# A change to a kernel

A Trainium2 kernel in raw Bass. Each change is traced through the code before it is run; then its result is given, and at the end why.

## The inputs

From the reference program:

~~~python
kernel_name = 'mk_macaron_d2_jaxref_r8_ec32c8'
~~~

The reference program's inputs, by name, type and shape:

~~~text
L0_attn_x: float32 [16, 256, 128]
L0_attn_Wq: float32 [128, 128]
L0_attn_Wk: float32 [128, 128]
L0_attn_Wv: float32 [128, 128]
L0_attn_Wbeta: float32 [16, 128]
L0_attn_bbeta: float32 [16]
L0_attn_Wmix: float32 [16, 128]
L0_attn_bmix: float32 [16]
L0_attn_Wgate: float32 [8, 128]
L0_attn_bgate: float32 [8]
L0_attn_Wout: float32 [128, 128]
L0_attn_bout: float32 [128]
L0_attn_ln_g: float32 [128]
L0_attn_ln_b: float32 [128]
L0_ffn_CB: float32 [128, 128]
L0_ffn_SCB: float32 [128]
L0_ffn_bias: float32 [128]
L1_attn_Wk: float32 [128, 128]
L1_attn_bk: float32 [128]
L1_attn_gk: float32 [128]
L1_attn_betak: float32 [128]
L1_attn_Wq: float32 [128, 128]
L1_attn_bq: float32 [128]
L1_attn_gq: float32 [128]
L1_attn_betaq: float32 [128]
L1_attn_Wv: float32 [128, 128]
L1_attn_bv: float32 [128]
L1_attn_gv: float32 [128]
L1_attn_betav: float32 [128]
L1_ffn_Wq: float32 [128, 128]
L1_ffn_bq: float32 [128]
L1_ffn_Wk: float32 [128, 128]
L1_ffn_bk: float32 [128]
L1_ffn_Wv: float32 [128, 128]
L1_ffn_bv: float32 [128]
L1_ffn_Wo: float32 [128, 128]
L1_ffn_bo: float32 [128]
L1_ffn_router_w: float32 [128, 1]
L1_ffn_router_b: float32 [1]
L1_ffn_W1: float32 [4, 128, 512]
L1_ffn_b1: float32 [4, 512]
L1_ffn_W2: float32 [4, 512, 128]
L1_ffn_b2: float32 [4, 128]
L1_ffn_ln1_g: float32 [128]
L1_ffn_ln1_b: float32 [128]
L1_ffn_ln2_g: float32 [128]
L1_ffn_ln2_b: float32 [128]
~~~

## The kernel

This version passes the check below. Parts that the changes do not touch are left out, as marked.

~~~python
from contextlib import ExitStack
import numpy as np
import concourse.bass as bass
from concourse import mybir
ALU = mybir.AluOpType
ACT = mybir.ActivationFunctionType
AX_X = mybir.AxisListType.X
F32 = mybir.dt.float32
BF16 = mybir.dt.bfloat16
I32 = mybir.dt.int32
P = 128
SEQS, T = 16, 256
TILES = SEQS * T // P
TP = 4
N = TP * P
# ... lines 16 to 34 left out
PACK = {}
# ... lines 36 to 43 left out
def need(engine, sem, value):
    if not isinstance(value, int) or value > 0:
        engine.wait_ge(sem, value)
# ... lines 47 to 55 left out
def over(ap, shape):
    return ap.to_broadcast(shape)
def program(nc, x, pack, rows, w1, w2, out):
    with ExitStack() as ctx:
# ... lines 60 to 63 left out
        bank = [ctx.enter_context(nc.psum_tensor(f"bank{i}", [P, 512], F32)) for i in range(8)]
# ... lines 65 to 75 left out
        mv = sb("mv", [P, TP, 2])
        ve = sb("ve", [P, TP])
        rs = sb("rs", [P, TP])
# ... lines 79 to 90 left out
        def wt(name):
            a, n = PACK[name]
            return W[:, a:a + n]
# ... lines 94 to 97 left out
        with ExitStack() as early:
# ... lines 99 to 103 left out
            I0 = sb("I0", [P, 512], scope=early)
            I1 = sb("I1", [P, 512], scope=early)
            Y0 = [sb(f"Y0_{i}", [P, TP, P], scope=early) for i in range(2)]
            YR0 = sb("YR0", [P, TP, P], scope=early)
            YT0 = sb("YT0", [P, N], scope=early)
            ex = sb("ex", [P, 2, N], scope=early)
            re = sb("re", [P, 2, N], scope=early)
            qf = sb("qf", [P, N], scope=early)
            kT = [sb(f"kT{i}", [P, N], scope=early) for i in range(2)]
# ... lines 113 to 120 left out
            E0 = sb("E0", [P, TP, 40], scope=early)
            E1 = sb("E1", [P, TP, 40], scope=early)
# ... lines 123 to 126 left out
            DD0 = [sb(f"DD0_{i}", [P, 1024], scope=early) for i in range(2)]
            DD1 = [sb(f"DD1_{i}", [P, 512], scope=early) for i in range(2)]
            SS = [sb(f"SS{i}", [P, 768], scope=early) for i in range(2)]
            A0 = [sb(f"A0_{i}", [P, 4, T], scope=early) for i in range(2)]
# ... lines 131 to 192 left out
        class F:
            link = sem("ffn_link")
            var = sem("ffn_var")
            rstd = sem("ffn_rstd")
            norm = sem("ffn_norm")
# ... lines 198 to 201 left out
        class L:
# ... lines 203 to 205 left out
            link_post = sem("lin_link_post")
            link_out = sem("lin_link_out")
            var = sem("lin_var")
            rstd = sem("lin_rstd")
            norm = sem("lin_norm")
            turned = sem("lin_turned")
            copied = sem("lin_copied")
            qk = sem("lin_qk")
            exp4 = sem("lin_exp4")
# ... lines 215 to 219 left out
            e0 = sem("lin_e0")
            e1 = sem("lin_e1")
            qf = sem("lin_qf")
            qx = sem("lin_qx")
            stk = sem("lin_stk")
            yr = sem("lin_yr")
            bc = sem("lin_bc")
            bcused = sem("lin_bcused")
            s = sem("lin_s")
            scopied = sem("lin_scopied")
            a0 = sem("lin_a0")
            a1 = sem("lin_a1")
            av = sem("lin_av")
# ... lines 233 to 245 left out
        class A:
# ... lines 247 to 254 left out
            rstd = sem("heads_rstd")
            norm = sem("heads_norm")
# ... lines 257 to 291 left out
            yr = sem("heads_yr")
# ... lines 293 to 298 left out
        class E:
# ... lines 300 to 310 left out
            rstd = sem("exp_rstd")
            norm = sem("exp_norm")
            g = sem("exp_g")
            b = sem("exp_b")
        class V:
# ... lines 316 to 318 left out
            rstd = sem("attn_rstd")
            norm = sem("attn_norm")
# ... lines 321 to 336 left out
            av = sem("attn_av")
# ... lines 338 to 344 left out
        def token_stats(dve, src, st_, mv_, ve_, link, var_sem):
# ... lines 346 to 352 left out
            dve.tensor_scalar(ve_[:, :], mv_[:, :, 1], LN_EPS, None, ALU.add).then_inc(var_sem, 1)
        def token_norm(dve, src, dst, mv_, rs_):
            for t in range(TP):
                last = dve.tensor_scalar(dst(t), src(t), mv_[:, t, 0:1], rs_[:, t:t + 1], ALU.subtract, ALU.mult)
            return last
# ... lines 358 to 389 left out
        def _(sp):
# ... lines 391 to 401 left out
            def experts(run, xp):
# ... lines 403 to 418 left out
                def step(n, par, pre, mx, att, post, exp, fin):
                    other = 1 - par
# ... lines 421 to 464 left out
        def _(pool):
# ... lines 466 to 468 left out
            def ffn(run, xp):
                def step(n, par, pre, mid, main):
                    if pre:
                        power(F.var, F.rstd, n + (8 * run + 3), ve, rs)
                    if mid:
                        need(pool, x_done, n + (8 * xp - 6))
                        need(pool, x_done, n + 8 * xp)
                        pool.tensor_tensor(XB[1 - par][:, :, :], X[:, bass.ds((n + 1) * TP, TP), :], row4("qbias"),
                                           ALU.add).then_inc(F.xb, 1)
                short_steps(pool, step)
            def linear(run, xp):
                def step(n, par, pre, main, post):
                    if pre:
                        power(L.var, L.rstd, n + 2, ve, rs)
                    for i in range(8):
                        if post and i == 6:
                            power(L.var2, L.rstd2, n, ve2, rs2)
                        if post and i == 7:
                            need(pool, L.hn, n)
                            pool.tensor_tensor(HG[:, :, :], HN[:, :, :], row4("lng"), ALU.mult).then_inc(L.hg, 1)
                            need(pool, L.hg, n)
                            pool.tensor_tensor(HG[:, :, :], HG[:, :, :], row4("lnb"), ALU.add).then_inc(L.xd, 1)
                        if main:
# ... lines 492 to 496 left out
                            pool.tensor_tensor(A0[i % 2][:, 2:4, :],
                                               DD0[i % 2][:, 512:1024].rearrange("p (j t) -> p j t", j=2),
                                               over(s, [P, 2, T]), ALU.mult).then_inc(L.a1, 1)
# ... lines 500 to 502 left out
                            pool.tensor_tensor(A1[i % 2][:, :, :].rearrange("p (h j) t -> p h j t", h=2),
                                               DD1[i % 2][:, :].rearrange("p (h j t) -> p h j t", h=2, j=2),
                                               over(s, [P, 2, 2, P]), ALU.mult).then_inc(L.a1, 1)
                    if main:
                        need(pool, L.norm, n + 1)
                        need(pool, L.hr, n)
                        pool.tensor_tensor(YR0[:, :, :], Y0[par][:, :, :], row4("bout"), ALU.add).then_inc(L.yr, 1)
                pool.wait_ge(rest_loaded, 16 * REST)
                linear_steps(pool, step)
            def experts(run, xp):
                g8 = 8 * run
                def step(n, par, pre, mx, att, post, exp, fin):
# ... lines 515 to 517 left out
                    if mx:
# ... lines 519 to 521 left out
                        pool.tensor_tensor(V1[par][:, :, :, 0:D1],
                                           VS[:, :, :].rearrange("p t (h d) -> p t h d", h=H1), bv,
                                           ALU.add).then_inc(A.vcopied, 1)
# ... lines 525 to 538 left out
                    if fin:
                        need(pool, E.norm, c - 3)
                        pool.tensor_tensor(EG[:, :, :], EN[:, :, :], row4("ln2g"), ALU.mult).then_inc(E.g, 1)
                        need(pool, E.g, c - 3)
                        pool.tensor_tensor(EG[:, :, :], EG[:, :, :], row4("ln2b"), ALU.add).then_inc(E.b, 1)
                    if post:
                        need(pool, A.zn, c - 1)
                        pool.tensor_tensor(ZG[:, :, :], ZN[:, :, :], row4("ln1g"), ALU.mult).then_inc(A.zg, 1)
                        need(pool, A.zg, c - 1)
                        need(pool, E.acc, c * 4 - 15)
                        pool.tensor_tensor(XS[par][:, :, :], ZG[:, :, :], row4("ln1b"), ALU.add).then_inc(A.x1, 1)
                    if mx:
                        need(pool, A.norm, c + 1)
                        need(pool, A.z, c - 1)
                        pool.tensor_tensor(YR1[par][:, :, :], Y1[par][:, :, :], row4("bo"), ALU.add).then_inc(A.yr, 1)
# ... lines 554 to 564 left out
            def attn(run, xp):
                def rows3(name):
                    k = ROW[name]
                    return over(R[:, k:k + 3, :].rearrange("p (o k) c -> p o (k c)", o=1), [P, TP, 3 * P])
                def step(n, par, pre, mid, main):
                    other = 1 - par
                    if pre:
                        power(V.var, V.rstd, n + 3, ve, rs)
                    if mid:
                        need(pool, V.norm12, n + 2)
                        w = KQV[other][:, :, :, :].rearrange("p t k c -> p t (k c)")
                        pool.tensor_tensor(w, w, rows3("agk"), ALU.mult).then_inc(V.g, 1)
                        need(pool, V.g, n + 2)
                        pool.tensor_tensor(w, w, rows3("aek"), ALU.add).then_inc(V.kqv, 1)
                        need(pool, V.norm, n + 2)
                        need(pool, x_done, n + 8 * xp)
                        pool.tensor_tensor(YX[other][:, :, :], YV[other][:, :, :], X[:, bass.ds((n + 1) * TP, TP), :],
                                           ALU.add).then_inc(V.yx, 1)
# ... lines 583 to 597 left out
        def _(act):
            def ffn(run, xp):
                def step(n, par, pre, mid, main):
                    if mid:
                        need(act, F.turned, n + (8 * run + 2))
                        act.activation(FYT[1 - par][:, :], bank[1 - par][:, :], ACT.Copy).then_inc(F.copied, 1)
                short_steps(act, step)
            def linear(run, xp):
                hmask = wt("hmask")
# ... lines 607 to 612 stand in the diff
                            ss = SS[(i + 1) % 2]
                            need(act, L.s, n * 16 + (2 * i + 3))
                            act.activation(ss[:, 0:512], bank[2][:, :], ACT.Copy).then_inc(L.scopied, 1)
                            need(act, L.s, n * 16 + (2 * i + 4))
                            act.activation(ss[:, 512:768], bank[3][:, 0:T], ACT.Copy).then_inc(L.scopied, 1)
                        if (i == 0 and post) or (i == 4 and main):
                            done = n * 2 + i // 4 - 1
                            need(act, L.av, done * 4 + 4)
# ... lines 621 to 626 left out
                        if pre and i == 2:
                            need(act, L.turned, n + 2)
                            need(act, L.vmg, n + 1)
                            act.activation(YT0[:, :], bank[6][:, :], ACT.Copy).then_inc(L.copied, 1)
# ... lines 631 to 647 stand in the diff
                        if pre and i == 6:
                            need(act, L.bT, n + 2)
                            bt = bank[7][:, :].rearrange("p (b t) -> p b t", b=2)
                            act.activation(STK[other][:, :, 1:T], bt[:, :, 1:T], ACT.Copy).then_inc(L.stk, 1)
                            act.activation(STK[other][:, :, T + 1:T + P], bt[:, :, P + 1:T],
                                           ACT.Copy).then_inc(L.stk, 1)
                linear_steps(act, step)
            def experts(run, xp):
                g8 = 8 * run
                def relu(p, e, k):
# ... lines 658 to 661 left out
                    act.activation(HB[e % 2][:, k, :], bank[5][:, :], ACT.Relu,
                                   bias=W[:, b0:b0 + 1]).then_inc(E.relu, 1)
                def step(n, par, pre, mx, att, post, exp, fin):
# ... lines 665 to 673 left out
                    for i in range(SLOTS_H):
# ... lines 675 to 678 left out
                        if att:
# ... lines 680 to 682 left out
                            act.activation(PB[i % 4][:, :, :], bank[i % 2][:, :].rearrange("p (k t) -> p k t", k=2),
                                           ACT.Exp).then_inc(A.e, 1)
                        if pre and i == 11:
                            need(act, A.k, c + 2)
                            need(act, A.parts, c * 2 + 2)
                            act.activation(qk32[1][:, :], bank[6][:, :], ACT.Identity,
                                           bias=wt("bk")[:, 0:1]).then_inc(A.kev, 1)
# ... lines 690 to 706 left out
            def attn(run, xp):
                def step(n, par, pre, mid, main):
# ... lines 709 to 712 left out
                    if main:
# ... lines 714 to 730 left out
        def _(pe):
            ident = wt("ident")
            def ffn(run, xp):
                def step(n, par, pre, mid, main):
                    if main:
                        need(pe, F.copied, n + (8 * run + 1))
                        need(pe, x_done, n + (8 * xp - 1))
                        for t in range(TP):
                            last = pe.matmul(bank[2 + par][:, t * P:(t + 1) * P], FYT[par][:, t * P:(t + 1) * P],
                                             wt("cbt"), start=True, stop=True)
                        last.then_inc(F.mm, 1)
                    if mid:
                        need(pe, F.norm, n + (8 * run + 2))
# ... lines 744 to 747 left out
            def linear(run, xp):
                vm0 = PACK["vmg"][0]
                def sums(j, seq, par, s):
                    b = s // 4
                    s %= 4
                    need(pe, L.a0, j + 1)
                    need(pe, L.a1, j * 2 + 2)
                    if s % 2 == 0:
                        need(pe, L.ocopied, seq * 2 + (s // 2 - 1))
                    for c in range(4):
                        o = bank[4 + s // 2][32 * c:32 * c + 32, (s % 2) * T:(s % 2) * T + T]
                        v = VG[par]
                        pe.matmul(o, v[:, 2 * b, 2 * s + c // 2, :], A0[s % 2][:, c, :], start=True, stop=False)
                        last = pe.matmul(o[:, P:T], v[:, 2 * b + 1, 2 * s + c // 2, :], A1[s % 2][:, c, :],
                                         start=False, stop=True)
                    last.then_inc(L.av, 1)
                def decays(n, i, par, c):
                    b, s = i // 4, i % 4
                    need(pe, L.bcused, n * 24 + (3 * i + c - 1))
# ... lines 767 to 772 left out
                    last.then_inc(L.bc, 1)
                def scores(n, i, par, u):
                    b, s = i // 4, i % 4
                    need(pe, L.scopied, n * 16 + (2 * i + u - 1))
                    q = QX[par][:, b, 2 * s:2 * s + 2, :]
                    k = b * T + u * P
                    pe.matmul(bank[2 + u][:, 0:(T if u else 2 * T)], kT[par][:, k:k + P], q[:, :, P:T] if u else q,
                              start=True, stop=True).then_inc(L.s, 1)
                def turn_sums(n, main, b):
                    for t in (2 * b, 2 * b + 1):
# ... lines 783 to 785 left out
                        elif main:
# ... lines 787 to 794 left out
                def step(n, par, pre, main, post):
                    other = 1 - par
                    for i in range(8):
                        j = n * 8 + i
                        after = (n, i + 1, par) if i < 7 else (n + 1, 0, other)
                        after = after if (pre if i == 7 else main) else None
                        if post and i == 0:
                            turn_sums(n, main, 0)
                        if main:
                            decays(n, i, par, 2)
                        if after:
# ... lines 806 to 811 stand in the diff
                        if (i == 0 and post) or (i > 0 and main):
                            if i == 1:
                                need(pe, L.v_used, n + 1)
                            sums(j - 1, n * 2 + ((i - 1) // 4), par if i else other, (i - 1) % 8)
                        if after:
                            decays(*after, 1)
                        if post and i == 1:
                            turn_sums(n, main, 1)
                        if pre and i == 2:
                            need(pe, L.norm, n + 2)
                            need(pe, L.v_used, n + 1)
                            need(pe, L.ptused, n * 4 - 1)
                            for t in range(TP):
                                last = pe.transpose(bank[6][:, t * P:(t + 1) * P], Y0[other][:, t, :], ident)
# ... lines 826 to 828 left out
                            for t in range(TP):
                                last = pe.transpose(bank[7][:, t * P:(t + 1) * P], YO[:, t, :], ident)
                            last.then_inc(L.yoT, 1)
                        if pre and i == 3:
# ... lines 833 to 856 stand in the diff
                            for t in range(TP):
                                last = pe.transpose(bank[7][:, t * P:(t + 1) * P], BT[:, t, :], ident)
                            last.then_inc(L.bT, 1)
                            for t in range(TP):
                                last = pe.matmul(bank[6][:, t * P:(t + 1) * P], YT0[:, t * P:(t + 1) * P],
# ... lines 862 to 864 left out
            def experts(run, xp):
# ... lines 866 to 883 left out
                def weigh(q, par, seq, b, s):
                    need(pe, A.e, q + 1)
                    if s % 8 == 0:
                        need(pe, A.ocopied, seq * 2 + s // 8)
                    o = bank[4][32 * (s % 4):32 * (s % 4) + 32, (s // 4 % 2) * T:(s // 4 % 2) * T + T]
                    for kt in range(2):
                        last = pe.matmul(o, V1[par][:, 2 * b + kt, s, :], PB[s % 4][:, kt, :],
                                         start=(kt == 0), stop=(kt == 1))
                    last.then_inc(A.pv, 1)
# ... lines 893 to 907 left out
                def step(n, par, pre, mx, att, post, exp, fin):
                    c = n + g8
                    other = 1 - par
                    def upto(lag):
                        return n + (1 - lag + g8) if not isinstance(n, int) else min(max(n - lag + 1, 0), PAIRS) + g8
                    for i in range(SLOTS_H):
# ... lines 914 to 971 left out
                        if pre and i == 8:
# ... lines 973 to 975 left out
                            pe.matmul(bank[6][:, :], wt("q1"), YT1[:, :], start=True, stop=True).then_inc(A.q, 1)
# ... lines 977 to 980 left out
                        if pre and i == 10:
# ... lines 982 to 984 left out
                            pe.matmul(bank[6][:, :], wt("k1"), YT1[:, :], start=True, stop=True).then_inc(A.k, 1)
# ... lines 986 to 1013 left out
            def attn(run, xp):
                def step(n, par, pre, mid, main):
                    other = 1 - par
# ... lines 1017 to 1024 left out
                    if pre:
# ... lines 1026 to 1030 left out
                        a0 = PACK["kqv"][0]
                        for t in range(TP):
                            need(pe, V.biased, n * 4 + (t + 7))
                            pe.matmul(bank[1 + t % 2][:, 0:3 * P], YVT[:, t * P:(t + 1) * P], W[:, a0:a0 + 3 * P],
                                      start=True, stop=True).then_inc(V.proj, 1)
                    if main:
# ... lines 1037 to 1048 left out
                        last.then_inc(V.av, 1)
                    if mid:
                        need(pe, V.kqv, n + 2)
                        for h in range(2):
                            for t in range(TP):
                                last = pe.transpose(bank[3 + h][:, t * P:(t + 1) * P], KQV[other][:, t, h, :], ident)
# ... lines 1055 to 1061 left out
        def _(dve):
            def xs(n):
                return lambda t: X[:, bass.ds(n * TP + t, 1), :].rearrange("p o c -> p (o c)")
            def ffn(run, xp):
                def step(n, par, pre, mid, main):
                    if mid:
                        need(dve, F.rstd, n + (8 * run + 2))
                        token_norm(dve, xs(n + 1), lambda t: FY[1 - par][:, t, :], mv, rs).then_inc(F.norm, 1)
                    if pre:
                        link = Link(dve, F.link, n + (8 * run + 2), 2)
                        need(dve, x_done, n + (8 * xp - 5))
                        need(dve, F.norm, n + (8 * run + 2))
                        token_stats(dve, xs(n + 2), st, mv, ve, link, F.var)
                        link.close()
                    if main:
                        need(dve, F.mm, n + (8 * run + 1))
                        need(dve, F.xb, n + (8 * run + 1))
                        dve.tensor_tensor(X[:, bass.ds(n * TP, TP), :], tiles(2 + par), XB[par][:, :, :],
                                          ALU.add).then_inc(x_done, 1)
                short_steps(dve, step)
            def linear(run, xp):
                def finish_tiles(link, n, b, other):
                    ps = [bank[6 + u][:, :].rearrange("p (h e) -> p h e", e=32) for u in range(2)]
                    for u in range(2):
                        need(dve, L.pt, n * 4 + (2 * b + u - 3))
                        last = dve.tensor_scalar(den[:, u, :], ps[u][:, :, D0], DEN_EPS, None, ALU.add)
                    link(last)
                    link(dve.reciprocal(rec[:, :, :], den[:, :, :]))
                    link(dve.tensor_tensor(rw0[:, :, :], rec[:, :, :], WM[other][:, 2 * b:2 * b + 2, :], ALU.mult))
                    for u in range(2):
                        dve.tensor_tensor(PR[:, u, :, :], ps[u][:, :, 0:D0],
                                          over(rw0[:, u, :].unsqueeze(2), [P, HJ, D0]),
                                          ALU.mult).then_inc(L.ptused, 1)
                    need(dve, L.ptused, n * 4 + (2 * b - 2))
# ... lines 1096 to 1118 stand in the diff
                        link_ln, link_beta = Link(dve, L.link_ln, n + 1, 2), Link(dve, L.link_beta, n + 1, 7)
                        link_gate = Link(dve, L.link_gate, n + 1, 4)
                    if post:
                        link_post, link_out = Link(dve, L.link_post, n - 1, 6), Link(dve, L.link_out, n - 1, 2)
                    for i in range(8):
# ... lines 1124 to 1137 stand in the diff
                            link_gate(dve.tensor_tensor(MG[:, :, :],
                                                        bank[7][:, 0:TP * 40].rearrange("p (t c) -> p t c", t=TP),
                                                        over(R[:, r:r + 1, 0:40], [P, TP, 40]), ALU.add))
                            mix = MG[:, :, 0:HJ].rearrange("p t (h j) -> p t h j", j=J0)
                            link_gate(dve.tensor_tensor(mx[:, :, :], mix[:, :, :, 0], mix[:, :, :, 1], ALU.max))
                            dve.tensor_tensor(E0[:, :, 0:HJ].rearrange("p t (h j) -> p t h j", j=J0), mix,
# ... lines 1144 to 1157 stand in the diff
                            dve.tensor_tensor(SD[:, :, 0:H0], e[:, :, :, 0], e[:, :, :, 1], ALU.add)
                            link_gate(dve.tensor_scalar(SD[:, :, H0:32], E1[:, :, HJ:40], 1.0, None, ALU.add))
                            link_gate(dve.reciprocal(RD[:, :, :], SD[:, :, :]))
                            dve.tensor_tensor(WM[other][:, :, :].rearrange("p t (h j) -> p t h j", j=J0), e,
                                              over(RD[:, :, 0:H0].unsqueeze(3), [P, TP, H0, J0]), ALU.mult)
                            r = ROW["decay"]
                            link_beta(dve.tensor_tensor(bE[:, :, :], RD[:, :, HJ:32],
                                                        over(R[:, r:r + 1, 0:HJ], [P, TP, HJ]), ALU.mult))
# ... lines 1166 to 1171 stand in the diff
                            link_beta(dve.tensor_copy(part[2][:, :, :], bE[:, :, :]))
                            for k, c in enumerate(BETA_ROWS):
                                last = dve.tensor_copy(BT[:, :, c:c + HJ], part[k][:, :, :])
                            last.then_inc(L.bt, 1)
                            link_beta.close()
                        if post and i == 5:
                            need(dve, L.wo, n)
                            need(dve, L.yr, n)
                            dve.tensor_tensor(HR[:, :, :], tiles(6), YR0[:, :, :], ALU.add).then_inc(L.hr, 1)
                            need(dve, L.hr, n)
                            token_stats(dve, lambda t: HR[:, t, :], st2, mv2, ve2, link_out, L.var2)
                        if post and i == 6:
                            need(dve, L.rstd2, n)
                            token_norm(dve, lambda t: HR[:, t, :], lambda t: HN[:, t, :], mv2, rs2).then_inc(L.hn, 1)
                        if pre and i == 7:
                            need(dve, L.vmg, n + 2)
                            dve.tensor_tensor(VG[other][:, :, :, 0:D0],
                                              tiles(6).rearrange("p t (h e) -> p t h e", e=D0),
# ... lines 1190 to 1195 stand in the diff
                        link_post.close()
                        link_out.close()
                        need(dve, L.xd, n)
                        at = bass.ds((n - 1) * TP, TP)
                        dve.tensor_tensor(X[:, at, :], X[:, at, :], HG[:, :, :], ALU.add).then_inc(x_done, 1)
                dve.wait_ge(rest_loaded, 16 * REST)
                for name in ("ln2g", "ln2b"):
                    last = dve.tensor_scalar(row(name), row(name), 0.5, None, ALU.mult)
                last.then_inc(halved, 1)
                linear_steps(dve, step)
            def experts(run, xp):
# ... lines 1207 to 1216 left out
                def take(n, e):
# ... lines 1218 to 1220 left out
                    dve.tensor_tensor(YB[:, :, :], tiles(7), row4(f"b2_{e}"), ALU.add).then_inc(E.yused, 1)
                def gather(n, par, e):
                    c = n + g8
                    need(dve, E.yused, c * 4 + (e + 1))
                    if e == 0:
                        need(dve, E.mask, c + 1)
                        need(dve, E.norm, c)
                    for t in range(TP):
                        last = dve.scalar_tensor_tensor(out=AC[:, t, :], in0=YB[:, t, :],
                                                        scalar=MK[par][:, e, t:t + 1],
                                                        in1=(AC if e else XS[par])[:, t, :], op0=ALU.mult,
                                                        op1=ALU.add)
# ... lines 1233 to 1237 left out
                def moments(st_, mv_, ve_, link, var_sem):
# ... lines 1239 to 1242 left out
                    dve.tensor_scalar(ve_[:, :], mv_[:, :, 1], LN_EPS, None, ALU.add).then_inc(var_sem, 1)
                def scale(src, dst, mv_, rs_, tt):
                    for t in tt:
                        last = dve.tensor_scalar(dst(t), src(t), mv_[:, t, 0:1], rs_[:, t:t + 1], ALU.subtract,
                                                 ALU.mult)
                    return last
                def masks(n, par, acc):
# ... lines 1250 to 1253 left out
                    link(dve.tensor_tensor(KP[:, :, :], XS[par][:, :, :], row4("rw"), ALU.mult))
                    link(dve.tensor_reduce(key[0][:, :], KP[:, :, :], AX_X, ALU.add))
                    link(dve.tensor_scalar(key[0][:, :], key[0][:, :], row("rb")[:, 0:1], None, ALU.add))
# ... lines 1257 to 1267 left out
                def step(n, par, pre, mx, att, post, exp, fin):
                    c = n + g8
                    other = 1 - par
# ... lines 1271 to 1276 left out
                    def divide(t):
# ... lines 1278 to 1280 left out
                        dve.tensor_tensor(AN[:, t, :].rearrange("p (h e) -> p h e", e=D1), ps[:, :, 0:D1],
                                          over(rec1[:, t, :].unsqueeze(2), [P, H1, D1]),
                                          ALU.mult).then_inc(A.norm1, 1)
                    def y(t):
                        return Y1[other][:, t, :]
                    for i in range(SLOTS_H):
# ... lines 1287 to 1303 left out
                        if pre and i == 9:
                            need(dve, A.q, c + 2)
                            need(dve, A.r1, c * 2 + 2)
                            dve.tensor_scalar(qk32[0][:, :], bank[6][:, :], wt("bq")[:, 0:1], SCALE, ALU.add,
                                              ALU.mult).then_inc(A.qev, 1)
# ... lines 1309 to 1312 left out
                        if pre and i == 4:
                            scale(xs(n + 1), y, mv, rs, (2, 3)).then_inc(A.norm, 1)
# ... lines 1315 to 1325 left out
                        if post and i == 14:
                            need(dve, A.wo, c - 1)
                            need(dve, A.yr, c - 1)
                            dve.tensor_tensor(Z[:, :, :], tiles(6), YR1[par][:, :, :], ALU.add).then_inc(A.z, 1)
# ... lines 1330 to 1352 left out
                        if fin and i == 15:
                            need(dve, E.rstd, c - 3)
                            scale(lambda t: AC[:, t, :], lambda t: EN[:, t, :], mv3, rs3,
                                  range(TP)).then_inc(E.norm, 1)
# ... lines 1357 to 1362 left out
                        if fin and i == 25:
                            need(dve, E.b, c - 3)
                            at = bass.ds((n - 4) * TP, TP)
                            dve.tensor_tensor(X[:, at, :], X[:, at, :], EG[:, :, :], ALU.add).then_inc(x_done, 1)
# ... lines 1367 to 1373 left out
            def attn(run, xp):
                def step(n, par, pre, mid, main):
                    other = 1 - par
# ... lines 1377 to 1387 left out
                    if pre:
                        need(dve, V.rstd, n + 3)
                        need(dve, V.yx, n + 1)
                        token_norm(dve, xs(n + 2), lambda t: YV[par][:, t, :], mv, rs).then_inc(V.norm, 1)
# ... lines 1392 to 1397 left out
                    if pre:
                        k = ROW["abk"]
                        need(dve, V.norm12, n + 2)
                        for t in range(TP):
                            need(dve, V.proj, n * 4 + (t + 9))
                            dve.tensor_tensor(RAW[:, t, :, :].rearrange("p k c -> p (k c)"), bank[1 + t % 2][:, 0:3 * P],
                                              R[:, k:k + 3, :].rearrange("p k c -> p (k c)"),
                                              ALU.add).then_inc(V.biased, 1)
# ... lines 1406 to 1416 left out
                        dve.scalar_tensor_tensor(out=ve12[:, :], in0=dif12[:, :], scalar=0.25, in1=var12[:, :],
                                                 op0=ALU.mult, op1=ALU.add).then_inc(V.var12, 1)
# ... lines 1419 to 1448 left out
            dve.tensor_copy(rs[:, :], I1[:, 0:TP]).then_inc(setup_done, 1)
            dve.wait_ge(x_loaded, 16 * PAIRS)
            dve.tensor_copy(rs2[:, :], I1[:, 0:TP]).then_inc(x_done, 8)
# ... lines 1452 to 1505 left out
~~~

## The check

Each version is built for the chip and then run in the instruction-level simulator with its race detector on. The run must end, and the outputs must be finite and agree with the reference within bounds. A version can fail by a data race, a semaphore race, a deadlock, NaN or inf, wrong values, a read of memory that it has not written, or a refusal by the build. The simulator fills memory that was never written with NaN and refuses most reads of bytes that still belong to an earlier tile.

## Change 1, to the kernel above

~~~diff
--- before.py
+++ after.py
@@ -607,6 +607,9 @@
                 def step(n, par, pre, main, post):
                     other = 1 - par
                     for i in range(8):
+                        if pre and i == 4:
+                            need(act, L.e0, n + 2)
+                            act.activation(E1[:, :, :], E0[:, :, :], ACT.Exp).then_inc(L.e1, 1)
                         if (main, pre)[i == 7]:
                             need(act, L.a0, n * 8 + i)
                             need(act, L.a1, n * 16 + 2 * i)
@@ -631,17 +634,14 @@
                         if post and i == 2:
                             need(act, L.yoT, n)
                             act.activation(YOT[:, :], bank[7][:, :], ACT.Copy).then_inc(L.yoc, 1)
-                        if pre and i == 3:
-                            need(act, L.qf, n + 1)
-                            for h, b in ((0, 7), (1, 6)):
-                                need(act, L.qk, n * 2 + (3 + h))
-                                act.activation(ex[:, h, :], bank[b][:, :], ACT.Exp).then_inc(L.exp4, 1)
-                                act.activation(re[:, h, :], bank[b][:, :], ACT.Relu).then_inc(L.exp4, 1)
-                        if pre and i == 4:
-                            need(act, L.e0, n + 2)
-                            act.activation(E1[:, :, :], E0[:, :, :], ACT.Exp).then_inc(L.e1, 1)
+                        if pre and i in (3, 4):
+                            h, b = ((0, 6), (1, 7))[i - 3]
+                            need(act, L.qf, n * 2 + 2)
+                            need(act, L.qk, n * 2 + (3 + h))
+                            act.activation(ex[:, h, :], bank[b][:, :], ACT.Exp).then_inc(L.exp4, 1)
+                            act.activation(re[:, h, :], bank[b][:, :], ACT.Relu).then_inc(L.exp4, 1)
                         if pre and i in (5, 6):
-                            need(act, L.qf, n + 2)
+                            need(act, L.qf, n * 2 + 3)
                             for h in range(4 * (i - 5), 4 * (i - 5) + 4):
                                 act.activation(QX[other][:, :, h, :], qf[:, :].rearrange("p (b t) -> p b t", b=2),
                                                ACT.Copy, scale=hmask[:, h:h + 1]).then_inc(L.qx, 1)
@@ -806,6 +806,7 @@
                             if i == 7:
                                 need(pe, L.qx, n * 8 + 16)
                                 need(pe, L.stk, n * 2 + 4)
+                                need(pe, L.qf, n * 2 + 4)
                             scores(*after, 0)
                             decays(*after, 0)
                             scores(*after, 1)
@@ -833,24 +834,24 @@
                             need(pe, L.copied, n + 2)
                             need(pe, L.yoc, n)
                             need(pe, L.ptused, n * 4)
-                            pe.matmul(bank[7][:, :], wt("q0"), YT0[:, :], start=True, stop=True).then_inc(L.qk, 1)
-                            pe.matmul(bank[6][:, :], wt("k0"), YT0[:, :], start=True, stop=True).then_inc(L.qk, 1)
-                            need(pe, L.exp4, n * 4 + 6)
                             for t in range(TP):
                                 last = pe.matmul(bank[7][:, 40 * t:40 * t + 40], YT0[:, t * P:(t + 1) * P],
                                                  W[:, vm0 + P:vm0 + 168], start=True, stop=True)
                             last.then_inc(L.mg, 1)
+                            pe.matmul(bank[6][:, :], wt("q0"), YT0[:, :], start=True, stop=True).then_inc(L.qk, 1)
+                        if pre and i == 4:
+                            need(pe, L.e0, n + 2)
+                            pe.matmul(bank[7][:, :], wt("k0"), YT0[:, :], start=True, stop=True).then_inc(L.qk, 1)
                         if post and i == 4:
                             if pre:
-                                need(pe, L.exp4, n * 4 + 8)
+                                need(pe, L.exp4, n * 4 + 6)
                             need(pe, L.yoc, n)
                             for t in range(TP):
                                 last = pe.matmul(bank[6][:, t * P:(t + 1) * P], YOT[:, t * P:(t + 1) * P],
                                                  wt("out0"), start=True, stop=True)
                             last.then_inc(L.wo, 1)
                         if pre and i == 6:
-                            if not post:
-                                need(pe, L.exp4, n * 4 + 8)
+                            need(pe, L.exp4, n * 4 + 8)
                             need(pe, L.hr, n)
                             need(pe, L.e0, n + 2)
                             need(pe, L.bt, n + 2)
@@ -1096,23 +1097,23 @@
                     pr = PR[:, :, :, :].rearrange("p u (h j) e -> p (u h) j e", j=J0)
                     dve.tensor_tensor(YO[:, 2 * b:2 * b + 2, :].rearrange("p u (h e) -> p (u h) e", e=D0),
                                       pr[:, :, 0, :], pr[:, :, 1, :], ALU.add).then_inc(L.yo, 1)
-                def slot(n, i):
+                def scan(n, i, c):
                     j = n * 8 + i
-                    need(dve, L.a0, j - 1)
-                    need(dve, L.a1, j * 2 - 2)
-                    for c in range(3):
-                        if c == 2:
-                            need(dve, L.bcused, j * 3 + 1)
-                            need(dve, L.scopied, j * 2 + 1)
-                            need(dve, L.av, j - 1)
-                            s = SS[i % 2][:, 0:256].rearrange("p (o t) -> p o t", o=1)
-                            dve.tensor_tensor(A0[i % 2][:, 0:2, :],
-                                              DD0[i % 2][:, 0:512].rearrange("p (j t) -> p j t", j=2),
-                                              over(s, [P, 2, T]), ALU.mult).then_inc(L.a0, 1)
-                        need(dve, L.bc, j * 3 + (c + 1))
-                        dst = DD0[i % 2][:, 512 * c:512 * c + 512] if c < 2 else DD1[i % 2][:, :]
-                        dve.tensor_tensor_scan(dst, bank[(3 * i + c) % 2][:, :], (I0 if c < 2 else I1)[:, :], 0.0,
-                                               ALU.mult, ALU.add).then_inc(L.bcused, 1)
+                    if c == 0:
+                        need(dve, L.a0, j - 1)
+                        need(dve, L.a1, j * 2 - 2)
+                    need(dve, L.bc, j * 3 + (c + 1))
+                    dst = DD0[i % 2][:, 512 * c:512 * c + 512] if c < 2 else DD1[i % 2][:, :]
+                    dve.tensor_tensor_scan(dst, bank[(3 * i + c) % 2][:, :], (I0 if c < 2 else I1)[:, :], 0.0,
+                                           ALU.mult, ALU.add).then_inc(L.bcused, 1)
+                def weigh(n, i):
+                    j = n * 8 + i
+                    need(dve, L.bcused, j * 3 + 1)
+                    need(dve, L.scopied, j * 2 + 1)
+                    need(dve, L.av, j - 1)
+                    s = SS[i % 2][:, 0:256].rearrange("p (o t) -> p o t", o=1)
+                    dve.tensor_tensor(A0[i % 2][:, 0:2, :], DD0[i % 2][:, 0:512].rearrange("p (j t) -> p j t", j=2),
+                                      over(s, [P, 2, T]), ALU.mult).then_inc(L.a0, 1)
                 def step(n, par, pre, main, post):
                     other = 1 - par
                     if pre:
@@ -1124,14 +1125,6 @@
                         if pre and i == 0:
                             need(dve, x_done, n + (8 * xp - 6))
                             token_stats(dve, xs(n + 1), st, mv, ve, link_ln, L.var)
-                        if main:
-                            slot(n, i)
-                        if pre and i == 1:
-                            need(dve, L.rstd, n + 2)
-                            need(dve, L.yr, n)
-                            token_norm(dve, xs(n + 1), lambda t: Y0[other][:, t, :], mv, rs).then_inc(L.norm, 1)
-                        if post and i in (0, 1):
-                            finish_tiles(link_post, n, i, other)
                         if pre and i == 4:
                             need(dve, L.mg, n + 2)
                             r = ROW["bmg"]
@@ -1144,14 +1137,23 @@
                                               over(mx[:, :, :].unsqueeze(3), [P, TP, H0, J0]), ALU.subtract)
                             dve.tensor_scalar(E0[:, :, HJ:40], MG[:, :, HJ:40], -1.0, None,
                                               ALU.mult).then_inc(L.e0, 1)
+                        if main:
+                            scan(n, i, 0)
+                            scan(n, i, 1)
+                            weigh(n, i)
+                            if i < 7:
+                                scan(n, i, 2)
+                        if pre and i == 1:
+                            need(dve, L.rstd, n + 2)
+                            need(dve, L.yr, n)
+                            token_norm(dve, xs(n + 1), lambda t: Y0[other][:, t, :], mv, rs).then_inc(L.norm, 1)
+                        if post and i == 0:
+                            finish_tiles(link_post, n, 0, other)
                         if pre and i == 4:
                             need(dve, L.qx, n * 8 + 8)
                             need(dve, L.exp4, n * 4 + 6)
                             dve.scalar_tensor_tensor(out=qf[:, :], in0=ex[:, 0, :], scalar=1.0, in1=re[:, 0, :],
-                                                     op0=ALU.min, op1=ALU.add)
-                            need(dve, L.exp4, n * 4 + 8)
-                            dve.scalar_tensor_tensor(out=kT[other][:, :], in0=ex[:, 1, :], scalar=1.0,
-                                                     in1=re[:, 1, :], op0=ALU.min, op1=ALU.add).then_inc(L.qf, 1)
+                                                     op0=ALU.min, op1=ALU.add).then_inc(L.qf, 1)
                         if pre and i == 4:
                             need(dve, L.e1, n + 2)
                             e = E1[:, :, 0:HJ].rearrange("p t (h j) -> p t h j", j=J0)
@@ -1166,6 +1168,9 @@
                             link_beta(dve.tensor_scalar(bE[:, :, :], bE[:, :, :], 0.9999, None, ALU.min))
                             link_beta(dve.tensor_copy(part[0][:, :, :], bE[:, :, :]))
                         if pre and i == 5:
+                            need(dve, L.exp4, n * 4 + 8)
+                            dve.scalar_tensor_tensor(out=kT[other][:, :], in0=ex[:, 1, :], scalar=1.0,
+                                                     in1=re[:, 1, :], op0=ALU.min, op1=ALU.add).then_inc(L.qf, 1)
                             link_beta(dve.tensor_tensor(bR[:, :, :], bE[:, :, :], part[0][:, :, :], ALU.subtract))
                             link_beta(dve.tensor_copy(part[1][:, :, :], bR[:, :, :]))
                             link_beta(dve.tensor_tensor(bE[:, :, :], bR[:, :, :], part[1][:, :, :], ALU.subtract))
@@ -1190,6 +1195,10 @@
                                               over(RD[:, :, H0:HJ].unsqueeze(3), [P, TP, H0, D0]), ALU.mult)
                             dve.tensor_copy(VG[other][:, :, :, D0], RD[:, :, H0:HJ]).then_inc(L.v_used, 1)
                             link_gate.close()
+                        if main and i == 7:
+                            scan(n, i, 2)
+                        if post and i == 1:
+                            finish_tiles(link_post, n, 1, other)
                     if pre:
                         link_ln.close()
                     if post:
~~~

### Trace

1. The hunks, in order.
 - ACT: the `E1` exp moves to the head of i=4, before the SS copies.
 - ACT: the q/k Exp and Relu split over i=3 (h=0, bank 6) and i=4 (h=1, bank 7). `L.qf` waits change to `n*2+2` and `n*2+3`.
 - PE i=7: an added `need(pe, L.qf, n * 2 + 4)`.
 - PE i=3: mg goes first to bank 7, then q0 to bank 6. At i=4, k0 goes to bank 7 behind `L.e0`. The out0 wait drops to exp4 `n*4+6`, and i=6 always waits for `n*4+8`.
 - DVE: `slot` becomes `scan` and `weigh`. The E0 block moves before the scans, `qf` and `kT` each increment `L.qf`, and kT moves to i=5.
 - DVE: at i=7, scan c=2 moves after the VG write. `finish_tiles(…,1,…)` moves to the end of i=1.

2. `L.qf` arithmetic. It now rises twice per pre step. For n=-1, qf brings 1 and kT brings 2. QX waits for 2n+3=1, and PE at i=7 waits for 2n+4=2. For n=0 the counts are 3 and 4, with waits 3 and 4; for n=6 they are 15 and 16, with waits 15 and 16. Both increments come from DVE, whose queue the Trainium skill calls strict FIFO, and each threshold names one of them. The printed users of `L.qf` are all converted.

3. `L.qk` and `L.exp4`. q0 gives qk 2n+3 and k0 gives 2n+4; ACT waits for `n*2+(3+h)`, h=0 with bank 6 and h=1 with bank 7. The banks match q0 in 6 and k0 in 7. ACT brings exp4 to 4n+6 after q and 4n+8 after k. At n=-1 that is 2 and 4, as DVE asks before qf and kT.

4. Could ACT overwrite `ex` or `re` early? Both halves wait for qf ≥ 2n+2, which is the previous step's kT; the earlier qf read precedes it on DVE. At n=0 the value is 2, both reads of step -1. Closed for both halves.

5. Bank 7. Contents by turn: PT tiles, yoT at i=2, mg at i=3, k0 at i=4, bT at i=6.
 - mg follows `need(pe, L.yoc, n)` and `need(pe, L.ptused, n * 4)`, so from n=1 on the previous readers are done; at n=0 the bT copies of step -1 are covered by `need(pe, L.stk, n * 2 + 4)` at its PE i=7.
 - k0 waits for e0 ≥ n+2. The increment sits on the last E0 write, after `link_gate` on the MG add that reads bank 7.
 - bT waits for exp4 4n+8, the k Relu. Each handover is a wait on the reader.

6. Bank 6. Contents: PT tiles, YT0's source at i=2, q0 at i=3, out0 at i=4, vmg at i=6. q0 follows `L.copied` n+2, the ACT read. out0 needs exp4 4n+6, exactly the q Relu. Is the weaker value too weak? k is no longer in bank 6, so 4n+6 covers every ACT read. vmg follows hr n and exp4 4n+8. With no post (n=-1 and n=0), exp4 ≥ 4 and exp4 ≥ 8 still cover q.

7. `kT[other]` and qf. kT is written at DVE i=5. Its last readers are the previous step's slot 7 scores; DVE's weigh waits `L.scopied`, and those ACT copies waited for `L.s`, so they are finished. Its new readers are scores of slot 0 of n+1, issued at PE i=7. QX's qx wait no longer implies kT, but the added qf ≥ 2n+4 stands directly before `scores(*after, 0)`. `qf` is rewritten after qx ≥ 8n+8, all earlier QX reads.

8. Does the E0 move make a cycle? DVE i=4 now stops for mg n+2 before scan(4,0). PE reaches mg at the end of i=3. In n=0 it first needs:
 - decays(3,2): bcused 10, scan(3,0).
 - decays(4,0): bcused 11; decays(4,1): bcused 12, scan(3,2).
 - scores(4,0/1): scopied 7 and 8, from ACT i=2.
 - sums(slot 2): a0 ≥ 3 and a1 ≥ 6.
 - copied, from ACT i=2; from n=1 on also yoc, ocopied 4n (for slot 2's sums) and ptused 4n, the last from DVE i=1.
 None needs DVE past i=3, so mg arrives.

9. ACT i=4 starts with e0, which DVE gives without any ACT i=4 result. Its next copy needs s 11, from PE i=4 scores(5,0), which needs scopied 9 from ACT i=3. The output copy there waits for sums of slot 3, on PE i=4 before k0. Then the k Exp waits for k0. PE's k0 needs only e0 beyond its preceding work. decays(4,2) needs 13 and decays(5,0) and (5,1) need 14 and 15: scans of DVE i=4, placed before its exp4 and e1 waits. No cycle.

10. DVE i=5 runs slot 5 and then waits for exp4 4n+8. Slot 5 needs decays(5,2), on PE after k0 and out0. out0 waits only for the q exps, already issued on ACT. weigh(5) needs scopied 11, which ACT makes before the k exps. bT needs bt, after kT on DVE. The order is acyclic.

11. Scans. For i<7 the order scan 0, scan 1, weigh, scan 2 is what `slot` did. `weigh` keeps bcused 3j+1, scopied 2j+1 and av j-1. The a0 and a1 waits for DD reuse stay at c=0, ahead of all three scans.

12. The late scan(7,2). VG first waits for vmg n+2, from PE i=6. Does PE i=6 need bcused 24? Its decays(7,1) needs 3·7+1-1=21, so no. PE i=7's decays(after,1) needs 24, after vmg is issued. Pool's A1 for slot 7 also comes later, yet nothing printed makes VG depend on it. Lines 1190 to 1195 show no further wait in the diff's context. DD1[1] is not touched between. bcused increments stay in numerical order, since no other scan is issued before it.

13. `finish_tiles` 1 still follows the i=1 scans and norm, as before; the blocks between are for i=4 to 7. It reads WM[other] at i=1, before the i=4 write. PE's i=2 wait ptused 4n-1 and i=3 wait 4n are met by it.

14. Links and E buffers. link_gate order remains MG, mx, SD, RD (4), and link_beta has 7. DVE rewrites E0 after its own previous e1 wait, so ACT's read is done. ACT rewrites E1 behind e0 n+2, a DVE increment after the previous step's E1 reads. ACT.Exp reads PSUM or SBUF, and the matmul outputs are one bank of 512 fp32, all legal forms.

15. Values: mg, q0 and k0 read the same weights and YT0, whose rewrite waits for vmg n+1. The arithmetic is unchanged. The riskiest new access is k0 over mg in bank 7, closed by `need(pe, L.e0, n + 2)`; next is the later kT, closed by qf ≥ 2n+4. No fault was found, so a pass is forecast.

Verdict before the run: it passes the check (chance of passing: 88 in 100).

### Result

The version passed the check.

## Why change 1 passed

A near version deadlocked:

~~~text
DeadlockException: Deadlock detected!
simulate(): machine quiescent with 11 timeline(s) still parked — deadlock:
  Core 0: DVE waits for PE, PE waits for DVE.
  The program has branches, so an instruction said to be still to come may never run.
  Core 0: DVE is stuck at I-15237 (TensorScalarPtr, kernel.py:1087): lin_pt (Sem148) is 2 and must be >= 3. PE I-5580 (Matmult, kernel.py:792) adds 1 on each pass of its loop, and PE is stuck in that loop at I-5680; 15 more instructions would add to it.
[cut]
~~~

From that version to this one (the hunks that bear on the fault; 6 others are left out):

~~~diff
--- before.py
+++ after.py
@@ -1125,14 +1126,4 @@
                             need(dve, x_done, n + (8 * xp - 6))
                             token_stats(dve, xs(n + 1), st, mv, ve, link_ln, L.var)
-                        if main:
-                            scan(n, i, 0)
-                            scan(n, i, 1)
-                            weigh(n, i)
-                        if pre and i == 1:
-                            need(dve, L.rstd, n + 2)
-                            need(dve, L.yr, n)
-                            token_norm(dve, xs(n + 1), lambda t: Y0[other][:, t, :], mv, rs).then_inc(L.norm, 1)
-                        if post and i in (0, 1):
-                            finish_tiles(link_post, n, i, other)
                         if pre and i == 4:
                             need(dve, L.mg, n + 2)
@@ -1147,12 +1138,21 @@
                             dve.tensor_scalar(E0[:, :, HJ:40], MG[:, :, HJ:40], -1.0, None,
                                               ALU.mult).then_inc(L.e0, 1)
+                        if main:
+                            scan(n, i, 0)
+                            scan(n, i, 1)
+                            weigh(n, i)
+                            if i < 7:
+                                scan(n, i, 2)
+                        if pre and i == 1:
+                            need(dve, L.rstd, n + 2)
+                            need(dve, L.yr, n)
+                            token_norm(dve, xs(n + 1), lambda t: Y0[other][:, t, :], mv, rs).then_inc(L.norm, 1)
+                        if post and i == 0:
+                            finish_tiles(link_post, n, 0, other)
                         if pre and i == 4:
                             need(dve, L.qx, n * 8 + 8)
                             need(dve, L.exp4, n * 4 + 6)
                             dve.scalar_tensor_tensor(out=qf[:, :], in0=ex[:, 0, :], scalar=1.0, in1=re[:, 0, :],
-                                                     op0=ALU.min, op1=ALU.add)
-                            need(dve, L.exp4, n * 4 + 8)
-                            dve.scalar_tensor_tensor(out=kT[other][:, :], in0=ex[:, 1, :], scalar=1.0,
-                                                     in1=re[:, 1, :], op0=ALU.min, op1=ALU.add).then_inc(L.qf, 1)
+                                                     op0=ALU.min, op1=ALU.add).then_inc(L.qf, 1)
                         if pre and i == 4:
                             need(dve, L.e1, n + 2)
@@ -1193,6 +1196,8 @@
                             dve.tensor_copy(VG[other][:, :, :, D0], RD[:, :, H0:HJ]).then_inc(L.v_used, 1)
                             link_gate.close()
-                        if main:
+                        if main and i == 7:
                             scan(n, i, 2)
+                        if post and i == 1:
+                            finish_tiles(link_post, n, 1, other)
                     if pre:
                         link_ln.close()
~~~

The place that could most easily break is where DVE's third scan of slot 1 stands relative to `finish_tiles` for b=1. The rule comes from the code. On PE, `decays(*after, 1)` precedes `turn_sums(n, main, 1)` at i=1, so the scan that frees that decays must precede the DVE wait on `L.pt`.

In the near version, `scan(n, i, 2)` stood at the end of every slot, after `finish_tiles(link_post, n, i, other)`. The message has DVE waiting for lin_pt ≥ 3. With `n * 4 + (2 * b + u - 3)` that is n=1, b=1, u=0, so slot i=1. By then DVE has run scans 0 and 1 of that slot, and bcused is 24+3+2 = 29. PE's `decays(2,1)` needs 24+6+1-1 = 30, which only the third scan brings. The `turn_sums` that would raise lin_pt comes after it on PE. I-5680 is therefore likely that decays; the message does not name its wait.

Here `if i < 7: scan(n, i, 2)` runs right after `weigh` and brings 30 before `finish_tiles(link_post, n, 1, other)`. The old `slot` did the same.

Only slot 7 keeps the late scan. VG waits for vmg from PE i=6, whose `decays(7,1)` needs 24n+21. `scan(n, 6, 2)` has already brought that value.

On a chip. No chip run of this version is shown, and a pass in the simulator leaves that open.

The trace in hindsight. The forecast was right. Steps 11 and 12 decided it: scan 2 keeps its place for i<7, and the late slot 7 scan meets no earlier PE wait. Step 13 passes the place where the near version hung with "still follows the i=1 scans"; it never sets lin_pt 3 against bcused 30, so that cycle is closed only implicitly. Step 10 is false in "out0 waits only for the q exps": `need(pe, L.yoc, n)` stands there too. That wait is met from ACT i=2, so the conclusion holds. The other counts recompute correctly. The pass settles the deadlock doubts of steps 8 to 10 and 12 in the simulator. The `L.pt` increments are in left-out lines, and step 13 does not mention them.

To carry over. When a scan that frees a PSUM bank is moved later in a slot, compare the count PE still needs with every DVE wait now ahead of it, and check whether PE's answer to that wait is issued behind the starved instruction.
